# A change to a kernel

A Trainium2 kernel in raw Bass. Each change is traced through the code before it is run; then its result is given, and at the end why.

## The inputs

From the reference program:

~~~python
kernel_name = 'mk_conv_preact_d1_conv_nchw256_4d78be'
~~~

The reference program's inputs, by name, type and shape:

~~~text
x: float32 [4, 256, 64, 64]
L0_conv_ln1_w: float32 [256]
L0_conv_ln1_b: float32 [256]
L0_conv_ln2_w: float32 [256]
L0_conv_ln2_b: float32 [256]
L0_conv_qkv1_w: float32 [768, 256]
L0_conv_proj1_w: float32 [256, 256]
L0_conv_proj1_b: float32 [256]
L0_conv_qkv2_w: float32 [768, 256]
L0_conv_proj2_w: float32 [256, 256]
L0_conv_proj2_b: float32 [256]
L0_conv_qkv3_w: float32 [768, 256]
L0_conv_proj3_w: float32 [256, 256]
L0_conv_proj3_b: float32 [256]
L0_conv_tc_conv_w: float32 [256, 256]
L0_conv_tc_conv_b: float32 [256]
L0_conv_tc_bn1_g: float32 [256]
L0_conv_tc_bn1_b: float32 [256]
L0_conv_tc_pool_w: float32 [256, 256]
L0_conv_tc_bn2_g: float32 [256]
L0_conv_tc_bn2_b: float32 [256]
L0_conv_tc_trans_w: float32 [256, 1280]
L0_conv_tc_trans_b: float32 [256]
L0_conv_tc_bn3_g: float32 [256]
L0_conv_tc_bn3_b: float32 [256]
L0_conv_mlp_c1_w: float32 [1024, 256]
L0_conv_mlp_c1_b: float32 [1024]
L0_conv_mlp_bn1_g: float32 [1024]
L0_conv_mlp_bn1_b: float32 [1024]
L0_conv_mlp_dw_w: float32 [1024, 1, 3, 3]
L0_conv_mlp_dw_b: float32 [1024]
L0_conv_mlp_bn2_g: float32 [1024]
L0_conv_mlp_bn2_b: float32 [1024]
L0_conv_mlp_c2_w: float32 [256, 1024]
L0_conv_mlp_c2_b: float32 [256]
L0_conv_mlp_bn3_g: float32 [256]
L0_conv_mlp_bn3_b: float32 [256]
~~~

## The kernel

This version passes the check below. Parts that the changes do not touch are left out, as marked.

~~~python
from contextlib import ExitStack
import concourse.bass as bass
# ... lines 3 to 8 stand in the diff
B, C, H, W = 4, 256, 64, 64
HID = 4 * C
P = 128
CT = C // P
HT = HID // P
PX = H * W
CH_ROWS = 8
CHUNK = CH_ROWS * W
NCH = H // CH_ROWS
HEADS, HD = 8, C // 8
PAIRS = HEADS // 2
QB, KB = 8, 10
NQ, NK = QB * QB, KB * KB
HALO = 3
EPS = 1e-5
START = 1
# ... lines 25 to 31 stand in the diff
        n = len(range(px, W, r))
        starts = list(range(0, n - QB + 1, QB))
        if starts[-1] + QB < n:
            starts.append(n - QB)
# ... lines 36 to 40 left out
def runs_of(r):
    starts = [c0 for c0, _ in blocks_of(r)]
    out, i = [], 0
    while i < len(starts):
        n, d = 1, QB * r
        while i + n < len(starts) and starts[i + n] - starts[i + n - 1] == d:
            n += 1
        out.append((i, n, starts[i], d))
        i += n
    return out
BLOCKS = {r: blocks_of(r) for r in (1, 2, 3)}
NBMAX = 9
KBANK = 512 // NK
STRIP_BASE = {1: 0, 2: 8, 3: 16}
BLOCK_BASE = {1: 0, 2: 8 * len(BLOCKS[1]), 3: 8 * len(BLOCKS[1]) + 8 * len(BLOCKS[2])}
STRIPS_PER_B = 25
BLOCKS_PER_B = BLOCK_BASE[3] + 9 * len(BLOCKS[3])
TAIL_STRIPS = NCH + 1
VECS = ["ln1_w", "ln1_b", "ln2_w", "ln2_b", "proj1_b", "proj2_b", "proj3_b", "tc_conv_b", "tc_bn1_g", "tc_bn1_b",
# ... lines 60 to 67 left out
CONST_COLS = _at
def build(nc, x, wqkv, wproj, wtrans, wconv, wpool, wc1, wc2, wdw, vecs, hvecs, consts, out):
    with ExitStack() as ctx:
        def sb(name, shape, dt=F32):
            return ctx.enter_context(nc.sbuf_tensor(name, shape, dt))
# ... lines 73 to 79 stand in the diff
        tsum_w = sb("tsum_w", [P, CT, C])
        c1_w = sb("c1_w", [P, CT, HID])
        c2_w = sb("c2_w", [P, HT, C])
        dw_w = sb("dw_w", [P, HT, 9])
        vec = sb("vec", [P, len(VECS), CT])
        hvec = sb("hvec", [P, len(HVECS), HT])
        V = {n: vec[:, i, :] for i, n in enumerate(VECS)}
# ... lines 87 to 90 left out
        identb = sb("identb", [P, P], BF16)
        pair_b = sb("pair_b", [NQ, P], BF16)
        mask_b = sb("mask_b", [NQ, 4 * NK], BF16)
# ... lines 94 to 112 stand in the diff
        sq = work[:, 0:2 * CHUNK].rearrange("p (a n) -> p a n", a=2)
        std = work[:, 1024:1536]
# ... lines 115 to 121 stand in the diff
        gt = [gflat[:, o + i * CHUNK:o + (i + 1) * CHUNK] for i in range(2)]; o += 2 * CHUNK
        cv = [gflat[:, o + i * CHUNK:o + (i + 1) * CHUNK] for i in range(2)]; o += 2 * CHUNK
# ... lines 124 to 135 stand in the diff
        s1, s2, s3, f3 = sm(0), sm(2), sm(4), sm(6)
        b1c, bias0, fb, tb3 = sm(8), sm(10), sm(12), sm(14)
        hb, hs1, hs2 = sm(16, HT), sm(24, HT), sm(32, HT)
        eps = sm(40, 1)
        ps = sb("ps", [P, 24])
# ... lines 141 to 159 stand in the diff
        cen2_ready, sq2_done, var2_ready, std2_done, rs2_done, n2_done = (sem(n) for n in ("cen2_ready", "sq2_done", "var2_ready", "std2_done", "rs2_done", "n2_done"))
        xv = x.rearrange("b (t p) h w -> b p t (h w)", p=P)
        x4 = x.rearrange("b (t p) h w -> b p t h w", p=P)
# ... lines 163 to 175 stand in the diff
                sp.wait_ge(fin_done, (b * TAIL_STRIPS + s) * CT + START)
                row = s * CH_ROWS - 1 + k0
                for t in range(CT):
                    sp.dma_start(xr[:, t, k0:k1, :], x4[b, :, t, bass.ds(row, k1 - k0), :]).then_inc(xr_in, 16)
                sp.wait_ge(fin_done, (b * TAIL_STRIPS + s + 1) * CT + START)
# ... lines 181 to 186 stand in the diff
                sp.wait_ge(out_sent, b * (TAIL_STRIPS * CT * 16) + START)
                sp.dma_start(pool_w, wpool).then_inc(pw_in, 16)
                sp.dma_start(t4_w, wtrans[:, 8:10, :]).then_inc(pw_in, 16)
                sp.wait_ge(acc_added, (b + 1) * STRIPS_PER_B * CT + START)
                residual(b, 0, 1, CH_ROWS)
                with sp.Fori(1, NCH) as s:
                    residual(b, s, 0, CH_ROWS)
                residual(b, NCH, 0, 1)
# ... lines 195 to 203 stand in the diff
            nc.gpsimd.memset(n1p[:], 0.0).then_inc(pads_zero, 1)
            pool.wait_ge(pads_zero, 3)
            def settle():
                pool.sem_inc(pool_passed, 1)
            def affine1(b, m, s):
                n = (b * NCH + s) * HT + m
                pool.wait_ge(gelu1_done, n + 1 + START)
                settle()
                nc.gpsimd.tensor_scalar(hs[:, m, 2:KB, 1:W + 1], gt[m % 2].rearrange("p (r w) -> p r w", r=CH_ROWS),
                                        hs1[:, m:m + 1], HV["mlp_bn1_b"][:, m:m + 1], ALU.mult, ALU.add).then_inc(h_done, 1)
            def shift(b, m, s):
# ... lines 215 to 217 left out
                nc.gpsimd.tensor_copy(hs[:, m, 0:2, 1:W + 1], hs[:, m, CH_ROWS:KB, 1:W + 1]).then_inc(shift_done, 1)
            def strip(b, s):
                for m in range(HT):
                    if isinstance(s, int):
                        pass
                    else:
                        pool.wait_ge(shift_done, (b * NCH + s) * HT + START)
                    affine1(b, m, s)
                    if m >= 1:
                        shift(b, m - 1, s)
                shift(b, HT - 1, s)
            with pool.Fori(0, B) as b:
# ... lines 230 to 237 stand in the diff
                pool.wait_ge(shift_done, (b + 1) * NCH * HT + START)
                settle()
# ... lines 240 to 246 stand in the diff
            mm = nc.tensor.matmul
            pe.wait_ge(w_in, 10 * 16)
            for i in range(3):
# ... lines 250 to 290 left out
            def front(b, c):
# ... lines 292 to 297 left out
                last.then_inc(cen_ready, 1)
                pe.wait_ge(xc_done, n + START)
# ... lines 300 to 302 left out
                last.then_inc(conv_ready, 1)
                pe.wait_ge(sq_done, n + 1 + START)
                pe.wait_ge(std_done, n + START)
                for k in range(CT):
                    last = mm(bank[2][:, :], meanm, sq[:, k, :], start=(k == 0), stop=(k == CT - 1))
                last.then_inc(var_ready, 1)
                pe.wait_ge(acc_init, n + START)
                for t in range(CT):
                    for k in range(CT):
                        mm(bank[5 + t][:, :], tsum_w[:, k, t * P:(t + 1) * P], gc[k], start=(k == 0), stop=False)
                pe.wait_ge(xc_done, n + 1 + START)
                for t in range(CT):
# ... lines 315 to 395 stand in the diff
                    if 0 <= i - 2 < nb:
                        weigh(i - 2)
                    if 0 <= i - 3 < nb:
# ... lines 399 to 408 stand in the diff
                n = b * NCH + s
                f = b * TAIL_STRIPS + s
                tc = [acc[:, k, bass.ds(s * CH_ROWS, CH_ROWS), :] for k in range(CT)] if fresh else None
# ... lines 412 to 424 left out
                def up(m):
                    q = n * HT + m
                    if m >= 2:
                        pe.wait_ge(gelu1_done, q - 1 + START)
# ... lines 429 to 448 left out
            with pe.Fori(0, B) as b:
                gn_and_pool(b)
                with pe.Fori(0, NCH) as c:
# ... lines 452 to 460 stand in the diff
                    tail(b, s, 0, CH_ROWS, True)
# ... lines 462 to 468 stand in the diff
            v = nc.vector
            dve.wait_ge(w_in, 10 * 16)
            nchain = [0]
            def link(ins):
                nchain[0] += 1
                ins.then_inc(gn_chain, 1)
                dve.wait_ge(gn_chain, nchain[0])
# ... lines 476 to 484 left out
            v.tensor_copy(left_b[:].rearrange("p j n -> p (j n)"), cc("left")[0:96, :])
            for i in range(2):
                v.tensor_copy(right_b[:, i, :], cc("right")[0:96, :])
# ... lines 488 to 493 stand in the diff
            link(v.tensor_scalar(hs2, HV["mlp_bn2_g"], BN_SCALE, None, ALU.mult))
            link(v.tensor_tensor(b1c, s1, V["tc_conv_b"], ALU.mult))
            link(v.tensor_tensor(b1c, b1c, V["tc_bn1_b"], ALU.add))
# ... lines 497 to 508 left out
            v.tensor_scalar(dw_w[:, :, 4:5], dw_w[:, :, 4:5], 1.0, None, ALU.add).then_inc(setup_v, 2)
            dve.wait_ge(setup_v, 3)
# ... lines 511 to 513 left out
            def group_norm(b):
                cnt = [0]
                def step(ins):
# ... lines 517 to 535 left out
                dve.wait_ge(gstd_done, b + 1 + START)
# ... lines 537 to 542 left out
                v.tensor_tensor(pg, pin, gr, ALU.mult).then_inc(g_ready, 1)
                dve.wait_ge(pool_ready, b + 1 + START)
                step(v.tensor_tensor(pv_, bank[7][:, 8:10], s2, ALU.mult))
                step(v.tensor_tensor(pv_, pv_, V["tc_bn2_b"], ALU.add))
                v.tensor_scalar(pv_, pv_, 0.0, None, ALU.max).then_inc(pool_done, 1)
                dve.wait_ge(tbias_ready, b + 1 + START)
                step(v.tensor_tensor(tb3, bank[7][:, 16:18], bias0, ALU.add))
                step(v.tensor_tensor(tb3, tb3, s3, ALU.mult))
                v.tensor_tensor(tb3, tb3, V["tc_bn3_b"], ALU.add).then_inc(tb3_done, 1)
                return cnt[0]
            GN_STEPS = 13
            def front(b, c):
                n = b * NCH + c
# ... lines 556 to 562 stand in the diff
                dve.wait_ge(init_ready, n + 1 + START)
# ... lines 564 to 594 stand in the diff
                        dve.wait_ge(mt_ready, bc0 + i - 1 + START)
                    v.tensor_reduce(mx[:, i % 2, :], bank[i % 2][:, 0:4 * NK].rearrange("p (j n) -> p j n", j=PAIRS), AX_X, ALU.max).then_inc(max_done, 1)
                def copy_max(i):
# ... lines 598 to 604 stand in the diff
                    v.reciprocal(rec[:, i % 2, :], o_[:, :, 64]).then_inc(rec_done, 1)
                    dve.wait_ge(rec_done, bc0 + i + 1 + START)
                    if i >= 2:
                        dve.wait_ge(at_ready, bc0 + i - 1 + START)
# ... lines 609 to 612 left out
                    last.then_inc(norm_done, 1)
                def copy_out(i):
                    c0, skip = BLOCKS[r][i]
                    dve.wait_ge(at_ready, bc0 + i + 1 + START)
                    if i == 0:
                        dve.wait_ge(comp_ready, sc * CT + START)
                    c0, skip = BLOCKS[r][i]
                    a = c0 + skip * r
# ... lines 621 to 628 stand in the diff
                        copy_max(i - 1)
                    if 0 <= i - 2 < nb:
# ... lines 631 to 641 stand in the diff
                if fresh:
                    dve.wait_ge(std2_done, n + 1 + START)
                    v.reciprocal(rstd, std).then_inc(rs2_done, 1)
# ... lines 645 to 649 left out
                for m in range(HT):
                    q = f * HT + m
                    if fresh:
                        dve.wait_ge(h_done, n * HT + m + 1 + START)
                    elif m == 0:
                        dve.wait_ge(hs_zero, b * 2 + 2 + START)
# ... lines 656 to 660 left out
                    for k in range(9):
                        win = hs[:, m, k0 + k // 3:k1 + k // 3, k % 3:k % 3 + W]
                        if k == 0:
                            v.tensor_scalar(cvm, win, dw_w[:, m, 0:1], HV["mlp_dw_b"][:, m:m + 1], ALU.mult, ALU.add).then_inc(tap_done, 1)
                        else:
                            dve.wait_ge(tap_done, q * 9 + k + START)
                            v.scalar_tensor_tensor(cvm, win, dw_w[:, m, k:k + 1], cvm, ALU.mult, ALU.add).then_inc(tap_done, 1)
                dve.wait_ge(c2_ready, (f + 1) * HT + START)
                for t in range(CT):
                    o_ = obv[:, t, k0:k1, :]
                    dve.wait_ge(out_sent, f * CT * 16 + START)
                    v.scalar_tensor_tensor(o_, bank[5 + t][:, k0 * W:k1 * W].rearrange("p (r w) -> p r w", r=k1 - k0), f3[:, t:t + 1],
                                           acc[:, t, bass.ds(s * CH_ROWS - 1 + k0, k1 - k0), :], ALU.mult, ALU.add).then_inc(res_done, 1)
                dve.wait_ge(xr_in, (f + 1) * CT * 16)
                for t in range(CT):
                    o_ = obv[:, t, k0:k1, :]
                    dve.wait_ge(res_done, f * CT + t + 1 + START)
                    v.scalar_tensor_tensor(o_, o_, fb[:, t:t + 1], xr[:, t, k0:k1, :], ALU.add, ALU.add).then_inc(fin_done, 1)
            with dve.Fori(0, B) as b:
# ... lines 680 to 705 stand in the diff
            act.wait_ge(setup_v, 3)
            def group_std(b):
                act.wait_ge(gn_chain, b * 13 + GN_BASE + 6)
                fn(gsd, gt2, ACT.Sqrt).then_inc(gstd_done, 1)
            def front(b, c):
                n = b * NCH + c
                act.wait_ge(cen_ready, n + 1 + START)
                act.wait_ge(var_ready, n + START)
                for t in range(CT):
                    last = fn(sq[:, t, :], bank[t][:, :], ACT.Square)
                last.then_inc(sq_done, 1)
                act.wait_ge(conv_ready, n + 1 + START)
                act.wait_ge(init_ready, n + START)
                for t in range(CT):
                    last = fn(xc[:, t, :], bank[3 + t][:, :], ACT.Relu, bias=b1c[:, t:t + 1], scale=s1[:, t:t + 1])
                last.then_inc(xc_done, 1)
                act.wait_ge(var_ready, n + 1 + START)
# ... lines 723 to 765 stand in the diff
                if fresh:
                    if isinstance(s, int):
                        act.wait_ge(acc_added, (b + 1) * STRIPS_PER_B * CT + START)
                        act.wait_ge(tb3_done, b + 1 + START)
# ... lines 770 to 780 left out
                    fn(std, bank[2][:, :], ACT.Sqrt, bias=eps).then_inc(std2_done, 1)
                def gelu1(m):
# ... lines 783 to 786 left out
                    else:
                        act.wait_ge(h_done, n * HT + START)
                    if isinstance(s, int) and m == 0:
                        act.wait_ge(hs_zero, b * 2 + 1 + START)
                    fn(gt[m % 2], bank[3 + m % 2][:, :], ACT.Gelu, bias=hb[:, m:m + 1]).then_inc(gelu1_done, 1)
                def gelu2(m):
# ... lines 793 to 796 left out
                    fn(h2[m % 2][:, k0 * W:k1 * W], cv[m % 2][:, k0 * W:k1 * W], ACT.Gelu).then_inc(gelu2_done, 1)
# ... lines 798 to 803 left out
            GN_BASE = SETUP_LINKS
            with act.Fori(0, B) as b:
# ... lines 806 to 819 stand in the diff
    def put(name, a):
        c[:a.shape[0], CO[name][0]:CO[name][0] + a.shape[1]] = a
# ... lines 822 to 877 left out
~~~

## The check

Each version is built for the chip and then run in the instruction-level simulator with its race detector on. The run must end, and the outputs must be finite and agree with the reference within bounds. A version can fail by a data race, a semaphore race, a deadlock, NaN or inf, wrong values, a read of memory that it has not written, or a refusal by the build. The simulator fills memory that was never written with NaN and refuses most reads of bytes that still belong to an earlier tile. The race detector takes semaphore waits and drains, with what follows from them, as order. Queue order serves between TensorE's matmuls and transposes, except in the row-tile case below; on another engine it does not order a compute instruction's write after an earlier compute instruction's read, whatever the distance. It also counts as data races, when nothing orders them, two engines on one PSUM bank and 32-partition quadrant, reads included; two matmuls from different row tiles of one tiling mode into one bank and quadrant; and two Pool instructions in which different Q7 cores both read or both write the same 16 partitions, the cores being counted from each operand's start partition. A wait on an engine's compute instruction covers its earlier compute instructions. Most reads of SBUF or PSUM bytes last written under another tensor's name are refused, padding included.

## Change 1, to the kernel above

~~~diff
--- before.py
+++ after.py
@@ -3,6 +3,7 @@
 from concourse import mybir
 F32 = mybir.dt.float32
 BF16 = mybir.dt.bfloat16
+F16 = mybir.dt.float16
 ALU = mybir.AluOpType
 ACT = mybir.ActivationFunctionType
 AX_X = mybir.AxisListType.X
@@ -25,7 +26,8 @@
 BN_SCALE = (1.0 + EPS) ** -0.5
 ROWS3 = 3 * 3 * QB
 N1H, N1W = ROWS3 + 2 * HALO, W + 2 * HALO
-STRIPS = {1: 8, 2: 8, 3: 9}
+LOOPS = {1: ((2 * QB, 0), (2 * QB, QB), 3), 2: ((2 * QB, 0), (2 * QB, 1), 3), 3: ((3 * QB, 0), (3 * QB, 1), 2)}
+REST = {1: (6 * QB, 7 * QB), 2: (6 * QB, 6 * QB + 1), 3: (6 * QB, 6 * QB + 1, 2, 3 * QB + 2, 6 * QB + 2)}
 def blocks_of(r):
     out = []
     for px in range(r):
@@ -73,7 +75,7 @@
         def sem(name):
             return ctx.enter_context(nc.semaphore(name))
         bank = [ctx.enter_context(nc.psum_tensor(f"bank{i}", [P, 512], F32)) for i in range(8)]
-        qkv_w = sb("qkv_w", [P, 3, CT, 3 * C])
+        qkv_w = sb("qkv_w", [P, 2, 3, CT, 3 * C], F16)
         comp_w = sb("comp_w", [P, 3, 2, C])
         conv_w = sb("conv_w", [P, CT, C])
         t0_w = sb("t0_w", [P, CT, C])
@@ -94,19 +96,25 @@
         left_b = sb("left_b", [96, 4, NK], BF16)
         right_b = sb("right_b", [96, 2, P], BF16)
         g = sb("g", [P, CT, PX])
-        n1p = sb("n1p", [P, CT, N1H, N1W])
+        n1p = sb("n1p", [P, 2, CT, N1H, N1W], F16)
         acc = sb("acc", [P, CT, ROWS3, W])
-        KW = NBMAX * NK
-        work = sb("work", [P, 2 * KW + 2 * KW + 2 * CHUNK + 3 * PAIRS * 65 + 2 * 512])
-        o = 0
-        nbk = work[:, o:o + 2 * KW].rearrange("p (k i n) -> p k i n", k=CT, i=NBMAX); o += 2 * KW
-        ks = work[:, o:o + 2 * KW].rearrange("p (k i n) -> p k i n", k=CT, i=NBMAX); o += 2 * KW
-        attn = work[:, o:o + 2 * CHUNK].rearrange("p (a r w) -> p a r w", a=2, r=CH_ROWS); o += 2 * CHUNK
-        vb = [work[0:NK, o + i * PAIRS * 65:o + (i + 1) * PAIRS * 65].rearrange("p (j c) -> p j c", j=PAIRS)
-              for i in range(3)]
-        o += 3 * PAIRS * 65
-        pb = [work[0:NK, o + i * 512:o + (i + 1) * 512] for i in range(2)]
-        qd = sb("qd", [P, CT, NBMAX, 4, NQ])
+        KW = 2 * CT * NBMAX * NK // 2
+        QW = 2 * CT * NBMAX * 4 * NQ // 2
+        VW = PAIRS * 65
+        gflat = g[:].rearrange("p a n -> p (a n)")
+        work = sb("work", [P, 3 * KW + 2 * CHUNK + VW])
+        def blocks16(a):
+            return a.bitcast(F16).rearrange("p (s k i n) -> p s k i n", s=2, k=CT, i=NBMAX)
+        qd0 = sb("qd0", [P, QW])
+        nbk = [blocks16(work[:, 0:KW]), blocks16(work[:, KW:2 * KW])]
+        ks = [blocks16(work[:, 2 * KW:3 * KW]), blocks16(gflat[:, QW:QW + KW])]
+        qd = [a.bitcast(F16).rearrange("p (s t i h q) -> p s t i h q", s=2, t=CT, i=NBMAX, h=4) for a in (qd0[:], gflat[:, 0:QW])]
+        attn = work[:, 3 * KW:3 * KW + 2 * CHUNK].rearrange("p (a r w) -> p a r w", a=2, r=CH_ROWS)
+        o = QW + KW
+        pb = [gflat[0:NK, o + i * 512:o + (i + 1) * 512] for i in range(2)]
+        o += 2 * 512
+        vb = [a.rearrange("p (j c) -> p j c", j=PAIRS) for a in (
+            gflat[0:NK, o:o + VW], gflat[0:NK, o + VW:o + 2 * VW], work[0:NK, 3 * KW + 2 * CHUNK:3 * KW + 2 * CHUNK + VW])]
         mx = sb("mx", [P, 2, PAIRS], BF16)
         rec = sb("rec", [P, 2, PAIRS])
         an = sb("an", [P, 2, PAIRS, HD])
@@ -115,7 +123,6 @@
         rstd = work[:, 1536:2048]
         nt = work[:, 2048:3072].rearrange("p (a n) -> p a n", a=2)
         xc = work[:, 3072:4096].rearrange("p (a n) -> p a n", a=2)
-        gflat = g[:].rearrange("p a n -> p (a n)")
         HSW = W + 2
         hs = gflat[:, 0:HT * KB * HSW].rearrange("p (m r w) -> p m r w", m=HT, r=KB)
         o = HT * KB * HSW
@@ -124,12 +131,14 @@
         h2 = [sq[:, i, :] for i in range(2)]
         xr = work[:, 3072:4096].rearrange("p (t r w) -> p t r w", t=CT, r=CH_ROWS)
         obv = work[:, 4096:5120].rearrange("p (t r w) -> p t r w", t=CT, r=CH_ROWS)
-        pr_w = n1p[:].rearrange("p a r w -> p (a r w)")[:, 0:3 * CT * C].rearrange("p (i k c) -> p i k c", i=3, k=CT)
-        tr_w = n1p[:].rearrange("p a r w -> p (a r w)")[:, 1536:1536 + 10 * C].rearrange("p (k c) -> p k c", k=10)
-        cst = n1p[:].rearrange("p a r w -> p (a r w)")[:, 4096:4096 + CONST_COLS]
+        stage = n1p[:].rearrange("p s a r w -> p (s a r w)").bitcast(F32)
+        qkv32 = gflat[:, 0:3 * CT * 3 * C].rearrange("p (i k c) -> p i k c", i=3, k=CT)
+        pr_w = stage[:, 0:3 * CT * C].rearrange("p (i k c) -> p i k c", i=3, k=CT)
+        tr_w = stage[:, 1536:1536 + 10 * C].rearrange("p (k c) -> p k c", k=10)
+        cst = stage[:, 4096:4096 + CONST_COLS]
         pool_w = work[:, 4096:4608].rearrange("p (k c) -> p k c", k=CT)
         t4_w = work[:, 4608:5120].rearrange("p (k c) -> p k c", k=CT)
-        st = sb("st", [P, CT, NCH, 6])
+        st = work[:, 0:CT * NCH * 6].rearrange("p (t c n) -> p t c n", t=CT, c=NCH)
         mv = sb("mv", [P, CT, 2])
         def sm(i, n=CT):
             return small[:, i:i + n]
@@ -141,19 +150,21 @@
         gstat = ps[:, 0:4]; gm = ps[:, 4:6]; gr = ps[:, 6:8]; gnb = ps[:, 8:10]; pg = ps[:, 10:12]; pv_ = ps[:, 12:14]
         gt2 = ps[:, 14:16]; gsd = ps[:, 16:18]; pin = ps[:, 18:20]
         w_in, setup_v, setup_p = sem("w_in"), sem("setup_v"), sem("setup_p")
-        pool_passed, pe_passed, dve_passed = sem("pool_passed"), sem("pe_passed"), sem("dve_passed")
+        pool_passed, pe_passed, dve_passed, act_passed = sem("pool_passed"), sem("pe_passed"), sem("dve_passed"), sem("act_passed")
         pads_zero, pw_in = sem("pads_zero"), sem("pw_in")
         x_in, stats, group_ready, gstd_done, g_ready = sem("x_in"), sem("stats"), sem("group_ready"), sem("gstd_done"), sem("g_ready")
         gn_chain, pool_ready, pool_done, tbias_ready = sem("gn_chain"), sem("pool_ready"), sem("pool_done"), sem("tbias_ready")
         tb3_done = sem("tb3_done")
         cen_ready, sq_done, var_ready, std_done, rs_done = sem("cen_ready"), sem("sq_done"), sem("var_ready"), sem("std_done"), sem("rs_done")
+        affine_done, n1_high = sem("affine_done"), sem("n1_high")
         n_done, n1_done = sem("n_done"), sem("n1_done")
         conv_ready, xc_done, init_ready, acc_init = sem("conv_ready"), sem("xc_done"), sem("init_ready"), sem("acc_init")
-        strip_in, qk_ready, dq_done, aq_done = sem("strip_in"), sem("qk_ready"), sem("dq_done"), sem("aq_done")
+        strip_in, piece_ready, hi_done, lo_done = sem("strip_in"), sem("piece_ready"), sem("hi_done"), sem("lo_done")
         v_ready, v_copied, s_ready, max_done = sem("v_ready"), sem("v_copied"), sem("s_ready"), sem("max_done")
         mt_ready, mt_copied, st_ready, exp_done = sem("mt_ready"), sem("mt_copied"), sem("st_ready"), sem("exp_done")
         pv_ready, rec_done, norm_done, at_ready, at_copied = sem("pv_ready"), sem("rec_done"), sem("norm_done"), sem("at_ready"), sem("at_copied")
         comp_ready, acc_added = sem("comp_ready"), sem("acc_added")
+        qd_zero = sem("qd_zero")
         hs_zero, t_done = sem("hs_zero"), sem("t_done")
         c1_ready, gelu1_done, h_done, tap_done, shift_done = sem("c1_ready"), sem("gelu1_done"), sem("h_done"), sem("tap_done"), sem("shift_done")
         gelu2_done, c2_ready, res_done, fin_done, xr_in, out_sent = sem("gelu2_done"), sem("c2_ready"), sem("res_done"), sem("fin_done"), sem("xr_in"), sem("out_sent")
@@ -163,13 +174,33 @@
         out4 = out.rearrange("b (t p) h w -> b p t h w", p=P)
         def halves(nb):
             return (0, KBANK), (KBANK, nb)
+        PIECES = (("q", 0, 0), ("q", 1, 0), ("k", 0, 0), ("k", 0, 1), ("k", 1, 0), ("k", 1, 1))
+        def piece_steps(nb):
+            return {3: 0, 4: 1, 6: 2, nb: 3, nb + 1: 4, nb + 2: 5}
+        def copies(nb, step):
+            return range(3 * step, min(nb, 3 * step + 3)) if step < 3 else ()
+        def walk(eng, b, first, strip):
+            first(b)
+            for r in (1, 2, 3):
+                one, two, steps = LOOPS[r]
+                base = STRIP_BASE[r]
+                with eng.Fori(0, steps) as p:
+                    strip(b, base, p * 2, 0, r, r, p * two[0] + two[1], p * one[0] + one[1])
+                    strip(b, base, p * 2 + 1, 1, r, r, p * one[0] + (one[0] + one[1]), p * two[0] + two[1])
+                rest = REST[r]
+                for n, row in enumerate(rest):
+                    if n + 1 < len(rest):
+                        nxt = (r, rest[n + 1])
+                    else:
+                        nxt = (r + 1, LOOPS[r + 1][0][1]) if r < 3 else None
+                    strip(b, base, 2 * steps + n, n % 2, r, *(nxt or (None, None)), row)
         block = ctx.enter_context(nc.Block())
         @block.sync
         def _(sp):
             for q in (out_sent,):
                 sp.sem_inc(q, START)
             for dst, src in ((pr_w, wproj), (tr_w, wtrans), (cst, consts), (vec[:], vecs), (hvec[:], hvecs),
-                             (qkv_w[:], wqkv), (conv_w[:], wconv), (c1_w[:], wc1), (c2_w[:], wc2),
+                             (qkv32, wqkv), (conv_w[:], wconv), (c1_w[:], wc1), (c2_w[:], wc2),
                              (dw_w[:], wdw)):
                 sp.dma_start(dst, src).then_inc(w_in, 16)
             def residual(b, s, k0, k1):
@@ -181,6 +212,7 @@
                 for t in range(CT):
                     sp.dma_start(out4[b, :, t, bass.ds(row, k1 - k0), :], obv[:, t, k0:k1, :]).then_inc(out_sent, 16)
             with sp.Fori(0, B) as b:
+                sp.wait_ge(setup_v, 3)
                 sp.wait_ge(fin_done, b * TAIL_STRIPS * CT + START)
                 for t in range(CT):
                     sp.dma_start(g[:, t, :], xv[b, :, t, :]).then_inc(x_in, 16)
@@ -195,9 +227,9 @@
             sp.wait_ge(out_sent, B * TAIL_STRIPS * CT * 16 + START)
         @block.gpsimd
         def _(pool):
-            for q in (h_done, shift_done, hs_zero):
+            for q in (h_done, shift_done, hs_zero, qd_zero):
                 pool.sem_inc(q, START)
-            nc.gpsimd.memset(qd[:], 0.0).then_inc(pads_zero, 1)
+            nc.gpsimd.memset(qd0[:], 0.0).then_inc(pads_zero, 1)
             nc.gpsimd.memset(acc[:], 0.0).then_inc(pads_zero, 1)
             pool.wait_ge(setup_v, 1)
             pool.wait_ge(setup_p, 2)
@@ -230,8 +262,11 @@
                 pool.wait_ge(init_ready, (b + 1) * NCH + START)
                 pool.wait_ge(var_ready, (b + 1) * NCH + START)
                 settle()
-                nc.gpsimd.memset(hs, 0.0).then_inc(hs_zero, 1)
-                pool.wait_ge(hs_zero, b * 2 + 1 + START)
+                nc.gpsimd.memset(gflat[:, 0:QW], 0.0).then_inc(qd_zero, 1)
+                pool.wait_ge(acc_added, (b + 1) * STRIPS_PER_B * CT + START)
+                settle()
+                nc.gpsimd.memset(hs[:, :, :, 0:HSW:HSW - 1], 0.0)
+                nc.gpsimd.memset(hs[:, :, 0:2, :], 0.0).then_inc(hs_zero, 1)
                 strip(b, 0)
                 with pool.Fori(1, NCH) as s:
                     strip(b, s)
@@ -240,7 +275,7 @@
                 nc.gpsimd.memset(hs[:, :, 2:3, :], 0.0).then_inc(hs_zero, 1)
         @block.tensor
         def _(pe):
-            for q in (cen_ready, var_ready, conv_ready, init_ready, group_ready, pool_ready, tbias_ready, qk_ready,
+            for q in (cen_ready, var_ready, conv_ready, init_ready, group_ready, pool_ready, tbias_ready, piece_ready,
                       v_ready, s_ready, mt_ready, st_ready, pv_ready, at_ready, comp_ready, cen2_ready, var2_ready,
                       c1_ready, c2_ready):
                 pe.sem_inc(q, START)
@@ -315,81 +350,82 @@
                     for k in range(CT):
                         last = mm(bank[5 + t][:, :], t0_w[:, k, t * P:(t + 1) * P], xc[:, k, :], start=False, stop=(k == CT - 1))
                 last.then_inc(init_ready, 1)
-            def strip(b, s, r):
-                sc = b * STRIPS_PER_B + STRIP_BASE[r] + s
+            def piece(sc, par, r, n):
+                kind, t, half = PIECES[n]
+                nb, x = len(BLOCKS[r]), nbk[par]
+                pe.wait_ge(lo_done, sc * 6 + n + START)
+                def inner(s, k, i0, i1):
+                    return x[:, s, k, i0:i1, :].rearrange("p i (y x) -> p i y x", y=KB)[:, :, 1:1 + QB, 1:1 + QB]
+                def product(to, col, moving):
+                    for m, (s, k) in enumerate([(s, k) for s in ((0, 0), (0, 1), (1, 0)) for k in range(CT)]):
+                        last = mm(to, qkv_w[:, s[0], r - 1, k, col:col + P], moving(s[1], k), start=(m == 0), stop=(m == 5))
+                    return last
+                if kind == "q":
+                    last = product(bank[3][:, :], t * P, lambda s, k: inner(s, k, 0, 8))
+                else:
+                    i0, i1 = halves(nb)[half]
+                    last = product(bank[3][:, 0:(i1 - i0) * NK], C + t * P, lambda s, k: x[:, s, k, i0:i1, :].rearrange("p i n -> p (i n)"))
+                    if half == 1 and nb > 8:
+                        last = product(bank[3][:, 448:512], t * P, lambda s, k: inner(s, k, 8, 9))
+                last.then_inc(piece_ready, 1)
+            def first(b):
+                pe.wait_ge(strip_in, b * STRIPS_PER_B + 1 + START)
+                for n in range(6):
+                    piece(b * STRIPS_PER_B, 0, 1, n)
+            def strip(b, base, s, par, r, nxt, nxt_row, row0):
+                sc = b * STRIPS_PER_B + (s + base)
                 nb = len(BLOCKS[r])
-                bc0 = b * BLOCKS_PER_B + BLOCK_BASE[r] + s * nb
-                wr = qkv_w[:, r - 1]
-                def inner(k, i0, i1):
-                    return nbk[:, k, i0:i1, :].rearrange("p i (y x) -> p i y x", y=KB)[:, :, 1:1 + QB, 1:1 + QB]
-                pe.wait_ge(strip_in, sc + 1 + START)
-                pe.wait_ge(at_copied, bc0 + START)
-                for t in range(CT):
-                    for k in range(CT):
-                        last = mm(bank[t][:, :], wr[:, k, t * P:(t + 1) * P], inner(k, 0, 8), start=(k == 0), stop=(k == CT - 1))
-                    last.then_inc(qk_ready, 1)
-                for half in range(2):
-                    i0, i1 = halves(nb)[half]
-                    for t in range(CT):
-                        for k in range(CT):
-                            last = mm(bank[4 + t + 2 * half][:, 0:(i1 - i0) * NK], wr[:, k, C + t * P:C + (t + 1) * P],
-                                      nbk[:, k, i0:i1, :].rearrange("p i n -> p (i n)"), start=(k == 0), stop=(k == CT - 1))
-                        if half == 1 and nb > 8:
-                            for k in range(CT):
-                                last = mm(bank[4 + t + 2 * half][:, 448:512], wr[:, k, t * P:(t + 1) * P], inner(k, 8, 9),
-                                          start=(k == 0), stop=(k == CT - 1))
-                        last.then_inc(qk_ready, 1)
-                pe.wait_ge(acc_added, sc * CT + START)
+                bc0 = b * BLOCKS_PER_B + (s * nb + BLOCK_BASE[r])
+                x, q, kk = nbk[par], qd[par], ks[par]
                 def values(i):
-                    if i >= 1:
-                        pe.wait_ge(v_copied, bc0 + i + START)
-                    for k in range(CT):
-                        last = mm(bank[2][0:NK, 0:C], nbk[:, k, i, :], wr[:, k, 2 * C:3 * C],
-                                  start=(k == 0), stop=(k == CT - 1))
+                    pe.wait_ge(v_copied, bc0 + i + START)
+                    if i == 0:
+                        pe.wait_ge(acc_added, sc * CT + START)
+                    for m, (s0, s1, k) in enumerate([(0, 0, 0), (0, 1, 0), (0, 0, 1), (0, 1, 1), (1, 0, 0), (1, 0, 1)]):
+                        last = mm(bank[2][0:NK, 0:C], x[:, s0, k, i, :], qkv_w[:, s1, r - 1, k, 2 * C:3 * C], start=(m == 0), stop=(m == 5))
                     last.then_inc(v_ready, 1)
                 def scores(i):
                     if i == 0:
-                        pe.wait_ge(dq_done, sc + 1 + START)
-                        pe.wait_ge(aq_done, sc + 1 + START)
-                    if i >= 2:
-                        pe.wait_ge(max_done, bc0 + i - 1 + START)
+                        pe.wait_ge(lo_done, (sc + 1) * 6 + START)
+                    pe.wait_ge(max_done, bc0 + max(i - 1, 0) + START)
                     mm(bank[i % 2][:, 0:4 * NK], pair_b[:], mask_b[:], start=True, stop=False)
                     for j in range(PAIRS):
                         t, u = j // 2, j % 2
                         last = mm(bank[i % 2][:, j * NK:(j + 1) * NK],
-                                  qd[:, t, i, 2 * u:2 * u + 2, :].rearrange("p h q -> p (h q)"), ks[:, t, i, :], start=False, stop=(j == PAIRS - 1))
+                                  q[:, 0, t, i, 2 * u:2 * u + 2, :].rearrange("p h q -> p (h q)"), kk[:, 0, t, i, :], start=False, stop=(j == PAIRS - 1))
                     last.then_inc(s_ready, 1)
                 def turn_max(i):
                     pe.wait_ge(max_done, bc0 + i + 1 + START)
-                    if i >= 1:
-                        pe.wait_ge(mt_copied, bc0 + i + START)
-                    nc.tensor.transpose(bank[3][0:PAIRS, 0:P // 2].bitcast(BF16), mx[:, i % 2, :], identb[:]).then_inc(mt_ready, 1)
+                    if i == 0:
+                        pe.wait_ge(acc_added, sc * CT + START)
+                    pe.wait_ge(at_copied, bc0 + max(i - 2, 0) + START)
+                    nc.tensor.transpose(bank[7][0:PAIRS, 128:128 + P // 2].bitcast(BF16), mx[:, i % 2, :], identb[:]).then_inc(mt_ready, 1)
                 def scores_t(i):
                     bk = bank[4 + i % 2]
                     pe.wait_ge(mt_copied, bc0 + i + 1 + START)
-                    if i >= 2:
-                        pe.wait_ge(exp_done, bc0 + i - 1 + START)
+                    pe.wait_ge(exp_done, bc0 + max(i - 1, 0) + START)
                     for t in range(CT):
-                        mm(bk[0:NK, t * 256:(t + 1) * 256], ks[:, t, i, :], qd[:, t, i].rearrange("p h q -> p (h q)"),
-                           start=(t == 0), stop=False)
+                        for m, (s0, s1) in enumerate([(0, 0), (0, 1), (1, 0)]):
+                            mm(bk[0:NK, t * 256:(t + 1) * 256], kk[:, s0, t, i, :], q[:, s1, t, i].rearrange("p h q -> p (h q)"),
+                               start=(t == 0 and m == 0), stop=False)
                     for j in range(PAIRS):
                         last = mm(bk[0:NK, j * P:(j + 1) * P], left_b[:, j, :], right_b[:, i % 2, :], start=False, stop=(j == PAIRS - 1))
                     last.then_inc(st_ready, 1)
                 def weigh(i):
                     pe.wait_ge(exp_done, bc0 + i + 1 + START)
-                    if i >= 1:
-                        pe.wait_ge(norm_done, bc0 + i + START)
+                    pe.wait_ge(norm_done, bc0 + i + START)
                     for j in range(PAIRS):
                         last = mm(bank[6][:, j * 65:(j + 1) * 65], pb[i % 2][:, j * P:(j + 1) * P], vb[i % 3][:, j, :], start=True, stop=True)
                     last.then_inc(pv_ready, 1)
                 def turn_out(i):
                     pe.wait_ge(norm_done, bc0 + i + 1 + START)
-                    if i >= 1:
-                        pe.wait_ge(at_copied, bc0 + i + START)
+                    pe.wait_ge(mt_copied, bc0 + min(i + 3, nb) + START)
                     nc.tensor.transpose(bank[7][:, 0:P], an[:, i % 2].rearrange("p j c -> p (j c)"), ident).then_inc(at_ready, 1)
+                values(0)
                 for i in range(nb + 3):
+                    if i + 1 < nb:
+                        values(i + 1)
                     if i < nb:
-                        values(i)
                         scores(i)
                     if 0 <= i - 1 < nb:
                         turn_max(i - 1)
@@ -399,10 +435,14 @@
                         turn_out(i - 3)
                     if 0 <= i - 1 < nb:
                         scores_t(i - 1)
+                    if nxt and i in piece_steps(nb):
+                        if piece_steps(nb)[i] == 0:
+                            pe.wait_ge(strip_in, sc + 2 + START)
+                        piece(sc + 1, 1 - par, nxt, piece_steps(nb)[i])
                 pe.wait_ge(at_copied, bc0 + nb + START)
                 for t in range(CT):
                     for hp in range(2):
-                        last = mm(bank[2 + t][:, :], comp_w[:, r - 1, hp, t * P:(t + 1) * P],
+                        last = mm(bank[(2, 7)[t]][:, :], comp_w[:, r - 1, hp, t * P:(t + 1) * P],
                                   attn[:, hp].rearrange("p r w -> p (r w)"), start=(hp == 0), stop=(hp == 1))
                     last.then_inc(comp_ready, 1)
             def tail(b, s, k0, k1, fresh):
@@ -452,9 +492,7 @@
                     front(b, c)
                 pe.wait_ge(acc_init, (b + 1) * NCH + START)
                 pe.sem_inc(pe_passed, 1)
-                for r in (1, 2, 3):
-                    with pe.Fori(0, STRIPS[r]) as s:
-                        strip(b, s, r)
+                walk(pe, b, first, strip)
                 pe.wait_ge(acc_added, (b + 1) * STRIPS_PER_B * CT + START)
                 tail(b, 0, 1, CH_ROWS, True)
                 with pe.Fori(1, NCH) as s:
@@ -462,7 +500,7 @@
                 tail(b, NCH, 0, 1, False)
         @block.vector
         def _(dve):
-            for q in (stats, g_ready, pool_done, tb3_done, rs_done, n_done, acc_init, strip_in, dq_done, max_done,
+            for q in (stats, g_ready, pool_done, tb3_done, rs_done, n_done, n1_high, n1_done, acc_init, lo_done, max_done,
                       mt_copied, rec_done, norm_done, at_copied, acc_added, tap_done, res_done, fin_done, rs2_done,
                       n2_done):
                 dve.sem_inc(q, START)
@@ -488,6 +526,11 @@
             v.tensor_copy(t0_w[:].rearrange("p k c -> p (k c)"), tr_w[:, 0:2, :].rearrange("p k c -> p (k c)"))
             link(v.tensor_tensor(tsum_w[:], tr_w[:, 2:4, :], tr_w[:, 4:6, :], ALU.add))
             v.tensor_tensor(tsum_w[:], tsum_w[:], tr_w[:, 6:8, :], ALU.add).then_inc(setup_v, 1)
+            for i in range(3):
+                last = v.tensor_copy(qkv_w[:, 0, i], qkv32[:, i])
+            link(last)
+            for i in range(3):
+                v.tensor_tensor(qkv_w[:, 1, i], qkv32[:, i], qkv_w[:, 0, i], ALU.subtract)
             for dst, n in ((s1, "tc_bn1_g"), (s2, "tc_bn2_g"), (s3, "tc_bn3_g"), (f3, "mlp_bn3_g")):
                 v.tensor_scalar(dst, V[n], BN_SCALE, None, ALU.mult)
             v.tensor_scalar(hs1, HV["mlp_bn1_g"], BN_SCALE, None, ALU.mult)
@@ -556,7 +599,7 @@
                 dve.wait_ge(std_done, n + 1 + START)
                 v.reciprocal(rstd, std).then_inc(rs_done, 1)
                 dve.wait_ge(rs_done, n + 1 + START)
-                dve.wait_ge(n1_done, n * CT + START)
+                dve.wait_ge(n1_done, n + START)
                 for t in range(CT):
                     last = v.tensor_tensor(nt[:, t, :], bank[t][:, :], rstd, ALU.mult)
                 last.then_inc(n_done, 1)
@@ -564,31 +607,43 @@
                 for t in range(CT):
                     last = v.tensor_copy(acc[:, t, bass.ds(c * CH_ROWS, CH_ROWS), :], bank[5 + t][:, :].rearrange("p (r w) -> p r w", r=CH_ROWS))
                 last.then_inc(acc_init, 1)
-            def strip(b, s, row0, r):
-                sc = b * STRIPS_PER_B + STRIP_BASE[r] + s
+                dve.wait_ge(affine_done, n + 1 + START)
+                rows = [[n1p[:, h, t, bass.ds(c * CH_ROWS + HALO, CH_ROWS), HALO:HALO + W] for t in range(CT)] for h in range(2)]
+                nr = [nt[:, t, :].rearrange("p (r w) -> p r w", r=CH_ROWS) for t in range(CT)]
+                for t in range(CT):
+                    last = v.tensor_copy(rows[0][t], nr[t])
+                last.then_inc(n1_high, 1)
+                dve.wait_ge(n1_high, n + 1 + START)
+                for t in range(CT):
+                    last = v.tensor_tensor(rows[1][t], nr[t], rows[0][t], ALU.subtract)
+                last.then_inc(n1_done, 1)
+            def low_part(sc, par, r, n):
+                kind, t, half = PIECES[n]
                 nb = len(BLOCKS[r])
-                bc0 = b * BLOCKS_PER_B + BLOCK_BASE[r] + s * nb
-                dve.wait_ge(v_ready, bc0 + START)
-                for k in range(CT):
-                    for i0, n, c0, d in runs_of(r):
-                        for i in range(n):
-                            a = c0 + i * d + HALO - r
-                            last = v.tensor_copy(nbk[:, k, i0 + i, :].rearrange("p (y x) -> p y x", y=KB),
-                                                 n1p[:, k, bass.ds(row0 + HALO - r, KB, r), a:a + (KB - 1) * r + 1:r])
-                last.then_inc(strip_in, 1)
-                dve.wait_ge(qk_ready, sc * 6 + 1 + START)
-                for h in range(4):
-                    hp = slice(HD * h, HD * h + HD)
-                    v.tensor_copy(qd[hp, 0, 0:8, h, :], bank[0][hp, :].rearrange("p (i q) -> p i q", q=NQ))
-                for half in range(2):
-                    i0, i1 = halves(nb)[half]
-                    dve.wait_ge(qk_ready, sc * 6 + 3 + 2 * half + START)
-                    last = v.tensor_copy(ks[:, 0, i0:i1, :].rearrange("p i n -> p (i n)"), bank[4 + 2 * half][:, 0:(i1 - i0) * NK])
-                if nb > 8:
+                q, kk = qd[par], ks[par]
+                dve.wait_ge(hi_done, sc * 6 + n + 1 + START)
+                def queries(i0, i1, psum):
                     for h in range(4):
                         hp = slice(HD * h, HD * h + HD)
-                        last = v.tensor_copy(qd[hp, 0, 8, h, :], bank[6][hp, 448:512])
-                last.then_inc(dq_done, 1)
+                        last = v.tensor_tensor(q[hp, 1, t, i0:i1, h, :], psum[hp, :].rearrange("p (i q) -> p i q", q=NQ), q[hp, 0, t, i0:i1, h, :], ALU.subtract)
+                    return last
+                if kind == "q":
+                    last = queries(0, 8, bank[3])
+                else:
+                    i0, i1 = halves(nb)[half]
+                    n_ = (i1 - i0) * NK
+                    last = v.tensor_tensor(kk[:, 1, t, i0:i1, :].rearrange("p i n -> p (i n)"), bank[3][:, 0:n_],
+                                           kk[:, 0, t, i0:i1, :].rearrange("p i n -> p (i n)"), ALU.subtract)
+                    if half == 1 and nb > 8:
+                        last = queries(8, 9, bank[3][:, 448:512])
+                last.then_inc(lo_done, 1)
+            def first(b):
+                for n in range(6):
+                    low_part(b * STRIPS_PER_B, 0, 1, n)
+            def strip(b, base, s, par, r, nxt, nxt_row, row0):
+                sc = b * STRIPS_PER_B + (s + base)
+                nb = len(BLOCKS[r])
+                bc0 = b * BLOCKS_PER_B + (s * nb + BLOCK_BASE[r])
                 def take_max(i):
                     dve.wait_ge(s_ready, bc0 + i + 1 + START)
                     if i >= 2:
@@ -598,7 +653,7 @@
                     dve.wait_ge(mt_ready, bc0 + i + 1 + START)
                     if i >= 2:
                         dve.wait_ge(st_ready, bc0 + i - 1 + START)
-                    v.tensor_copy(right_b[0:PAIRS, i % 2, :], bank[3][0:PAIRS, 0:P // 2].bitcast(BF16)).then_inc(mt_copied, 1)
+                    v.tensor_copy(right_b[0:PAIRS, i % 2, :], bank[7][0:PAIRS, 128:128 + P // 2].bitcast(BF16)).then_inc(mt_copied, 1)
                 def normalise(i):
                     dve.wait_ge(pv_ready, bc0 + i + 1 + START)
                     o_ = bank[6][:, 0:PAIRS * 65].rearrange("p (j c) -> p j c", j=PAIRS)
@@ -621,8 +676,6 @@
                     v.tensor_copy(attn[:, :, :, a:c0 + (QB - 1) * r + 1:r],
                                   bank[7][:, 0:P].rearrange("p (e y x) -> p e y x", e=2, y=QB)[:, :, :, skip:]).then_inc(at_copied, 1)
                 for i in range(nb + 3):
-                    if 0 <= i - 1 < nb and i - 1 >= 0:
-                        pass
                     if i < nb:
                         take_max(i)
                     if 0 <= i - 1 < nb:
@@ -631,11 +684,15 @@
                         normalise(i - 2)
                     if 0 <= i - 3 < nb:
                         copy_out(i - 3)
+                    if nxt and i - 1 in piece_steps(nb):
+                        low_part(sc + 1, 1 - par, nxt, piece_steps(nb)[i - 1])
+                if nxt:
+                    low_part(sc + 1, 1 - par, nxt, 5)
                 for t in range(CT):
                     dve.wait_ge(comp_ready, sc * CT + t + 1 + START)
                     dve.wait_ge(acc_added, sc * CT + t + START)
                     a = acc[:, t, bass.ds(row0, QB, r), :]
-                    v.tensor_tensor(a, bank[2 + t][:, :].rearrange("p (r w) -> p r w", r=QB), a, ALU.add).then_inc(acc_added, 1)
+                    v.tensor_tensor(a, bank[(2, 7)[t]][:, :].rearrange("p (r w) -> p r w", r=QB), a, ALU.add).then_inc(acc_added, 1)
             def tail(b, s, k0, k1, fresh):
                 n = b * NCH + s
                 f = b * TAIL_STRIPS + s
@@ -680,26 +737,19 @@
                 assert group_norm(b) == GN_STEPS
                 with dve.Fori(0, NCH) as c:
                     front(b, c)
-                dve.wait_ge(n1_done, (b + 1) * NCH * CT + START)
+                dve.wait_ge(n1_done, (b + 1) * NCH + START)
                 dve.wait_ge(init_ready, (b + 1) * NCH + START)
                 dve.wait_ge(acc_init, (b + 1) * NCH + START)
                 for i in range(3):
                     v.memset(vb[i][:, :, 64:65], 1.0)
-                with dve.Fori(0, STRIPS[1]) as s:
-                    strip(b, s, s * QB, 1)
-                with dve.Fori(0, 4) as by:
-                    with dve.Fori(0, 2) as py:
-                        strip(b, by * 2 + py, by * (2 * QB) + py, 2)
-                with dve.Fori(0, 3) as by:
-                    with dve.Fori(0, 3) as py:
-                        strip(b, by * 3 + py, by * (3 * QB) + py, 3)
+                walk(dve, b, first, strip)
                 tail(b, 0, 1, CH_ROWS, True)
                 with dve.Fori(1, NCH) as s:
                     tail(b, s, 0, CH_ROWS, True)
                 tail(b, NCH, 0, 1, False)
         @block.scalar
         def _(act):
-            for q in (gstd_done, sq_done, xc_done, std_done, n1_done, aq_done, v_copied, exp_done, gelu1_done,
+            for q in (gstd_done, sq_done, xc_done, std_done, affine_done, hi_done, strip_in, v_copied, exp_done, gelu1_done,
                       gelu2_done, t_done, sq2_done, std2_done):
                 act.sem_inc(q, START)
             fn = nc.scalar.activation
@@ -723,43 +773,68 @@
                 act.wait_ge(rs_done, n + START)
                 fn(std, bank[2][:, :], ACT.Sqrt, bias=eps).then_inc(std_done, 1)
                 act.wait_ge(n_done, n + 1 + START)
-                act.wait_ge(pads_zero, 3)
-                for t in range(CT):
-                    fn(n1p[:, t, bass.ds(c * CH_ROWS + HALO, CH_ROWS), HALO:HALO + W],
-                       nt[:, t, :].rearrange("p (r w) -> p r w", r=CH_ROWS), ACT.Identity,
-                       scale=V["ln1_w"][:, t:t + 1], bias=V["ln1_b"][:, t:t + 1]).then_inc(n1_done, 1)
-            def strip(b, s, r):
-                sc = b * STRIPS_PER_B + STRIP_BASE[r] + s
+                for t in range(CT):
+                    last = fn(nt[:, t, :], nt[:, t, :], ACT.Identity, scale=V["ln1_w"][:, t:t + 1], bias=V["ln1_b"][:, t:t + 1])
+                last.then_inc(affine_done, 1)
+            def copy_blocks(par, r, row0, blocks):
+                for i in blocks:
+                    a = BLOCKS[r][i][0] + HALO - r
+                    last = fn(nbk[par][:, :, :, i, :].rearrange("p s k (y x) -> p (s k) y x", y=KB),
+                              n1p[:, :, :, bass.ds(row0 + HALO - r, KB, r), a:a + (KB - 1) * r + 1:r].rearrange("p s k y x -> p (s k) y x"), ACT.Copy)
+                return last
+            def high_part(sc, par, r, n):
+                kind, t, half = PIECES[n]
                 nb = len(BLOCKS[r])
-                bc0 = b * BLOCKS_PER_B + BLOCK_BASE[r] + s * nb
-                act.wait_ge(qk_ready, sc * 6 + 2 + START)
-                for h in range(4):
-                    hp = slice(HD * h, HD * h + HD)
-                    fn(qd[hp, 1, 0:8, h, :], bank[1][hp, :].rearrange("p (i q) -> p i q", q=NQ), ACT.Copy)
-                for half in range(2):
-                    i0, i1 = halves(nb)[half]
-                    act.wait_ge(qk_ready, sc * 6 + 4 + 2 * half + START)
-                    last = fn(ks[:, 1, i0:i1, :].rearrange("p i n -> p (i n)"), bank[5 + 2 * half][:, 0:(i1 - i0) * NK], ACT.Copy)
-                if nb > 8:
+                q, kk = qd[par], ks[par]
+                act.wait_ge(piece_ready, sc * 6 + n + 1 + START)
+                def queries(i0, i1, psum):
                     for h in range(4):
                         hp = slice(HD * h, HD * h + HD)
-                        last = fn(qd[hp, 1, 8, h, :], bank[7][hp, 448:512], ACT.Copy)
-                last.then_inc(aq_done, 1)
+                        last = fn(q[hp, 0, t, i0:i1, h, :], psum[hp, :].rearrange("p (i q) -> p i q", q=NQ), ACT.Copy)
+                    return last
+                if kind == "q":
+                    last = queries(0, 8, bank[3])
+                else:
+                    i0, i1 = halves(nb)[half]
+                    last = fn(kk[:, 0, t, i0:i1, :].rearrange("p i n -> p (i n)"), bank[3][:, 0:(i1 - i0) * NK], ACT.Copy)
+                    if half == 1 and nb > 8:
+                        last = queries(8, 9, bank[3][:, 448:512])
+                last.then_inc(hi_done, 1)
+            def first(b):
+                act.wait_ge(n1_done, (b + 1) * NCH + START)
+                act.wait_ge(init_ready, (b + 1) * NCH + START)
+                act.sem_inc(act_passed, 1)
+                copy_blocks(0, 1, 0, range(len(BLOCKS[1]))).then_inc(strip_in, 1)
+                for n in range(6):
+                    high_part(b * STRIPS_PER_B, 0, 1, n)
+                act.wait_ge(qd_zero, b + 1 + START)
+            def strip(b, base, s, par, r, nxt, nxt_row, row0):
+                sc = b * STRIPS_PER_B + (s + base)
+                nb = len(BLOCKS[r])
+                bc0 = b * BLOCKS_PER_B + (s * nb + BLOCK_BASE[r])
                 def copy_v(i):
                     act.wait_ge(v_ready, bc0 + i + 1 + START)
-                    if i >= 3:
-                        act.wait_ge(pv_ready, bc0 + i - 2 + START)
+                    act.wait_ge(pv_ready, bc0 + max(i - 2, 0) + START)
                     fn(vb[i % 3][:, :, 0:64], bank[2][0:NK, 0:C].rearrange("p (j c) -> p j c", j=PAIRS), ACT.Copy).then_inc(v_copied, 1)
                 def exps(i):
                     act.wait_ge(st_ready, bc0 + i + 1 + START)
                     if i >= 2:
                         act.wait_ge(pv_ready, bc0 + i - 1 + START)
                     fn(pb[i % 2], bank[4 + i % 2][0:NK, :], ACT.Exp, scale=HD ** -0.5).then_inc(exp_done, 1)
-                for i in range(nb + 1):
-                    if i < nb:
-                        copy_v(i)
-                    if i >= 1:
+                copy_v(0)
+                for i in range(nb + 3):
+                    if i + 1 < nb:
+                        copy_v(i + 1)
+                    if 0 <= i - 1 < nb:
                         exps(i - 1)
+                    if nxt:
+                        todo = copies(len(BLOCKS[nxt]), i)
+                        if todo:
+                            last = copy_blocks(1 - par, nxt, nxt_row, todo)
+                            if todo[-1] + 1 == len(BLOCKS[nxt]):
+                                last.then_inc(strip_in, 1)
+                        if i in piece_steps(nb):
+                            high_part(sc + 1, 1 - par, nxt, piece_steps(nb)[i])
             def tail(b, s, k0, k1, fresh):
                 n = b * NCH + s
                 f = b * TAIL_STRIPS + s
@@ -806,14 +881,12 @@
                 group_std(b)
                 with act.Fori(0, NCH) as c:
                     front(b, c)
-                for r in (1, 2, 3):
-                    with act.Fori(0, STRIPS[r]) as s:
-                        strip(b, s, r)
+                walk(act, b, first, strip)
                 tail(b, 0, 1, CH_ROWS, True)
                 with act.Fori(1, NCH) as s:
                     tail(b, s, 0, CH_ROWS, True)
                 tail(b, NCH, 0, 1, False)
-SETUP_LINKS = 7
+SETUP_LINKS = 8
 def constants():
     import numpy as np
     c = np.zeros((P, CONST_COLS), np.float32)
~~~

### Trace

1. Inventory, in diff order.
 - F16 and LOOPS/REST added.
 - `qkv_w` becomes two F16 halves.
 - `n1p` becomes two F16 halves.
 - `work`, `qd0`, `nbk`, `ks`, `qd`, `attn`, `pb`, `vb` are laid out again over `work` and `g`.
 - `st` moves into `work[0:96]`.
 - Weights are staged in `g`.
 - Semaphores `act_passed`, `affine_done`, `n1_high`, `piece_ready`, `hi_done`, `lo_done` and `qd_zero` appear; `walk` appears.
 - SP waits `setup_v` 3.
 - Pool memsets change.
 - PE, DVE and ACT strips are pipelined through bank 3; the max transpose moves to bank 7.
 - `front` splits n1 on DVE.
 - SETUP_LINKS becomes 8.

2. Layout. KW = 1800, QW = 4608, VW = 260. In `work`: nbk 0:1800 and 1800:3600, ks[0] 3600:5400, attn 5400:6424, vb[2] 6424:6684. In `g`: qd[1] 0:4608, ks[1] 4608:6408, pb to 7432, vb to 7952, below 8192. Everything fits and stays under one name per tensor.

3. Space. qkv_w, n1p and qd0 keep their bytes; work grows 1024 B and st gives back 384 B, so 640 B net. The printed tensors, without vec, hvec and those in lines 87 to 90, come to about 209,700 B of the about 208 KiB that the Trainium skill (SBUF) leaves. The rest is not printed, so the total cannot be formed.

4. Setup. Does x overwrite `qkv32` before DVE has split it? SP waits `setup_v` 3, whose last increment follows the subtracts on DVE. The RAW on qkv_w high is covered by `link(last)`, and SETUP_LINKS rises by exactly that one link. The pool memset of n1p waits `setup_v` 1, and the staging views in n1p are read before it.

5. n1p writes. ACT's `pads_zero` wait is gone and DVE now writes n1p. What orders DVE after the pool memset? DVE already writes `acc`, memset by Pool, with no pads wait in the printed `front`; a wait therefore stands in unprinted lines. Its value (2 or 3) is not visible, so a little doubt stays.

6. Front, chunk n. DVE writes nt, ACT rewrites it in place after `n_done`, DVE waits `affine_done` n+1, writes the high half, waits `n1_high`, writes the low half, then increments `n1_done` once. The next nt write waits `n1_done` n. Counts match, 8 per batch, and DVE is the START owner. No cycle: ACT's affine needs only `n_done`.

7. `st` in work 0:96 overlaps sq. ACT writes sq after `group_std`, which waits chain step 6, behind the aggregate that feeds gsd. In the next batch DVE has waited the last `c2_ready`, so PE's h2 reads are over.

8. walk. r=1 rows are 0,8,16,24,32,40 then 48,56; r=2 rows 0,1,16,17,32,33,48,49; r=3 rows 0,1,24,25 then 48,49,2,26,50. Each `nxt_row` equals the next `row0` (at p=2, r=1: 48). Strips number 8+8+9 = 25. Parity starts at 0 for each r and the previous r ends on 1. The largest n1p row is 50+27 = 77 of 78, inside.

9. Pieces. For nb=8 PE issues pieces at 3,4,6,8,9,10; DVE takes them at 4,5,7,9,10 and after the loop. For nb=9: 3,4,6,9,10,11. Piece 1 at PE trip 4 waits `lo_done` of piece 0, in DVE trip 4, which needs scores(4), turn_max(3), weigh(2), turn_out(1), all issued earlier in PE trip 4. Piece 4 at trip 9 waits DVE trip 9: normalise(7) and copy_out(6), issued before it. Piece 5 behaves likewise. No cycle. Bank 3 passes PE, ACT (`hi_done`), DVE (`lo_done`), PE, so there is no collision.

10. Next-strip blocks. ACT copies 3, 3, then 2 or 3 blocks in trips 0 to 2, and `strip_in` reaches sc+2+START before PE trip 3 asks. Is nbk[1-par] still being read? Its last readers were values and pieces of the previous strip, both waited by ACT through `v_ready` and `piece_ready`. Writes to qd/ks[1-par] wait a `piece_ready` that comes after all matmuls of strip sc-1.

11. Bank 7. turn_max(i) waits `at_copied` i-2, exactly the turn_outs issued before it (through i-3); earlier copy_max is covered by scores_t's `mt_copied`. turn_out(i) waits `mt_copied` min(i+3, nb), covering turn_max(i+2). comp into banks 2 and 7 follows `at_copied` nb and `exp_done` nb, behind every copy_v. In the next strip values(0) and turn_max(0) wait `acc_added`.

12. Values. values(i+1) waits `v_copied` i+1. copy_v(i+1) waits `pv_ready` i-1, that is weigh(i-2), in PE trip i after values(i+1); exp(i-2) ran in ACT trip i-1. Progress holds and vb slots are free. At a strip's start bc0 covers all former uses.

13. qd[1] zeros. Pool clears g 0:4608 after init and var of all chunks; ACT waits `qd_zero` before strip 0 can write parity 1, and DVE follows `hi_done`. qd0 is never aliased, so its zeros last. vb ones are set each batch after `init_ready`, and PE meets them behind `lo_done`.

14. hs. Cleared now are columns 0 and 65 and rows 0:2; the interior is written by affine1 and the last strip clears row 2. The removed pool wait: affine1 waits `gelu1_done`, and ACT waited `hs_zero`, so shift and affine follow both memsets. Do the two memsets race? They overlap at rows 0:2, columns 0 and 65, both writing zero, with the same partitions per core. The stated rule names a write after a read and this is a write after a write, but no wait or drain stands between the two. Some doubt remains.

15. Operands. Matmul pairs agree in dtype: F16 with F16, BF16 with BF16, F32 with F32. DVE subtracts take at most one PSUM input, and quadrants match. copy_blocks merges (s k) with one stride (900 and 5460), giving four dims. The three-product split keeps near-fp32 accuracy; high-only scores feed only the max, which cancels in the normalisation.

16. Forecast. Nothing fails on every schedule. The riskiest new access is DVE's n1p write without a printed pads wait, implied by the acc write. Next are the overlapping memsets and the tight space. A pass is the likelier result, with a data race as the main alternative.

Verdict before the run: it passes the check (chance of passing: 75 in 100).

### Result

The version failed with a data race.

~~~text
PsumBankConflict: PSUM bank conflict (core 0): PE WRITE(bank7) and the earlier DVE READ(bank7) both use PSUM bank 7, partitions 0-31, and nothing orders them: the earlier instruction is DVE instruction #223 and engine PE is only synchronized with DVE instructions through #222.
Prior Instruction I-7657 : DVE TensorCopy wait:S[at_ready]>=R[DVE_tmp_7588] out=[dt.float32@work_set+5440:[[6684, 128], [64, 16], [1, 8]]] in=[dt.float32@bank7_set:[[512, 128], [1, 128]]]  update:S[at_copied]++1
Current Instruction I-1118 :  PE Matmult wait:S[mt_copied]>=R[PE_tmp_1075] out=[dt.float32@bank7_set:[[512, 128], [1, 128]]] in=[dt.float32@matc_set:[[640, 128], [1, 128]], dt.float32@an_set:[[256, 128], [1, 128]]] start_tensor_calc=True stop_tensor_calc=True is_transpose=True tile_size=(128, 128) tile_position=(0, 0)  update:S[at_ready]++1
~~~

## Why change 1 failed

Another version passed the same check. Against the failing version:

~~~diff
--- before.py
+++ after.py
@@ -266,7 +266,7 @@
                 pool.wait_ge(acc_added, (b + 1) * STRIPS_PER_B * CT + START)
                 settle()
                 nc.gpsimd.memset(hs[:, :, :, 0:HSW:HSW - 1], 0.0)
-                nc.gpsimd.memset(hs[:, :, 0:2, :], 0.0).then_inc(hs_zero, 1)
+                nc.gpsimd.memset(hs[:, :, 0:2, 1:W + 1], 0.0).then_inc(hs_zero, 1)
                 strip(b, 0)
                 with pool.Fori(1, NCH) as s:
                     strip(b, s)
@@ -420,6 +420,8 @@
                 def turn_out(i):
                     pe.wait_ge(norm_done, bc0 + i + 1 + START)
                     pe.wait_ge(mt_copied, bc0 + min(i + 3, nb) + START)
+                    if i + 2 >= nb:
+                        pe.wait_ge(at_copied, bc0 + i + START)
                     nc.tensor.transpose(bank[7][:, 0:P], an[:, i % 2].rearrange("p j c -> p (j c)"), ident).then_inc(at_ready, 1)
                 values(0)
                 for i in range(nb + 3):
~~~

The message reports `turn_out` writing `bank[7][:, 0:P]` while the previous `copy_out` may still be reading it. `turn_out(i)` must follow `copy_out(i-1)`. The change replaced its `at_copied` wait with `pe.wait_ge(mt_copied, bc0 + min(i + 3, nb) + START)`.

While i+2 < nb this holds: `turn_max(i+2)`, issued earlier in the same trip, waits `at_copied` bc0+i+START. At i = nb-2 no such `turn_max` exists. The remaining waits reach only `normalise(nb-2)`, and DVE issues `copy_out(nb-3)` right after it. That is the one-instruction gap, through #222 against #223. The message's `work_set+5440` is attn (5400) plus column 40: block 5 at r=1, nb=8. So `copy_out(5)` meets `turn_out(6)`. `turn_out(nb-1)` is protected by piece 4's `lo_done` wait only when `nxt` exists; in the last strip it is exposed too (not run).

The repair's `if i + 2 >= nb:` wait on `at_copied` bc0+i+START orders both tail cases after the read, a real cure. The passing version also narrows the second `hs` memset to columns `1:W + 1`, which ends its overlap with the first; that hunk does not touch bank 7 and has no part in this message.

The deciding rule is in the stated check and in the Trainium skill (PSUM): a TensorE write and a VectorE read of one bank and quadrant must not coincide. A chip can be harmed: `PSUM_COLLISION` and wrong reads where they overlap, and the same columns may be overwritten before they are copied.

The trace in hindsight. Step 11 went wrong. It said that the wait on `mt_copied` was "covering turn_max(i+2)" and stopped there. It tested `turn_out` against the new reader in bank 7, `copy_max`, but never against the old reader of its own columns, `copy_out(i-1)`, although the diff deletes `pe.wait_ge(at_copied, bc0 + i + START)` from `turn_out`.

Running the last trips for nb=8 would have shown it. In PE trip 9, `turn_max` is skipped and `weigh(7)` waits `norm_done` only to 7. `turn_out(6)` waits `norm_done` 7 and `mt_copied` 8, and piece 4 with its `lo_done` wait comes after it. In DVE trip 8, `copy_out(5)` stands behind `normalise(6)`.

The wait count in step 11 for `turn_max` is right; it protects `turn_out` only in the steady trips. Step 16 then ranked the n1p write and the memsets as riskiest; the message bears on neither.

To carry over. When a change drops a PSUM reuse wait in a software pipeline because a neighbouring stage waits on the same semaphore, check the drain trips where that neighbour is no longer issued, with and without a next strip.
